# Pacing of the indirect scatter and gather DMAs on the GpSimd queue in a two-layer mixture-of-experts kernel with attention between

A Trainium2 kernel in raw Bass, reviewed for correctness before it was run.

## The reference

~~~python
import numpy as np
import jax
import jax.numpy as jnp
def _softmax(x, axis=-1):
    return jax.nn.softmax(x, axis=axis)
def _gelu(x):
    return jax.nn.gelu(x, approximate=True)
def _silu(x):
    return jax.nn.silu(x)
def _sigmoid(x):
    return jax.nn.sigmoid(x)
def _layernorm(x, axis=-1, eps=1e-05):
    m = jnp.mean(x, axis=axis, keepdims=True)
    v = jnp.var(x, axis=axis, keepdims=True)
    return (x - m) / jnp.sqrt(v + eps)
def _scatter_add(tgt, idx, src, axis=0):
    return tgt.at[idx].add(src)
def _segment_sum(src, seg, n):
    return jax.ops.segment_sum(src, seg, n)
kernel_name = 'mk_macaron_d1_jaxref_r8_c54fbb'
def setup_inputs(seed: int=0):
    np.random.seed(seed)
    _w = jnp.asarray
    def _L0_attn_setup():
        import jax, jax.numpy as jnp
        import numpy as np
        key = jax.random.key(seed)
        ks = jax.random.split(key, 5)
        B, T, D = (4, 512, 128)
        x = jax.random.normal(ks[0], (B, T, D), dtype=jnp.float32)
        Wqkv = jax.random.normal(ks[1], (D, 3 * D), dtype=jnp.float32) * D ** (-0.5)
        bqkv = jax.random.normal(ks[2], (3 * D,), dtype=jnp.float32) * 0.02
        Wout = jax.random.normal(ks[3], (D, D), dtype=jnp.float32) * D ** (-0.5)
        bout = jax.random.normal(ks[4], (D,), dtype=jnp.float32) * 0.02
        return {'x': x, 'Wqkv': Wqkv, 'bqkv': bqkv, 'Wout': Wout, 'bout': bout}
    _L0_attn_in = _L0_attn_setup()
    def _L0_ffn_setup():
        import jax, jax.numpy as jnp
        import numpy as np
        N_EMBD = 128
        NUM_EXPERTS = 8
        TOP_K = 2
        D_FF = 4 * N_EMBD
        B, S = (4, 256)
        key = jax.random.key(seed)
        ks = jax.random.split(key, 7)
        scale = lambda fan_in: 1.0 / np.sqrt(fan_in)
        x = jax.random.normal(ks[0], (B, S, N_EMBD), dtype=jnp.float32)
        W_router = jax.random.normal(ks[1], (N_EMBD, NUM_EXPERTS), dtype=jnp.float32) * scale(N_EMBD)
        b_router = jnp.zeros((NUM_EXPERTS,), dtype=jnp.float32)
        W1 = jax.random.normal(ks[2], (NUM_EXPERTS, N_EMBD, D_FF), dtype=jnp.float32) * scale(N_EMBD)
        b1 = jnp.zeros((NUM_EXPERTS, D_FF), dtype=jnp.float32)
        W2 = jax.random.normal(ks[3], (NUM_EXPERTS, D_FF, N_EMBD), dtype=jnp.float32) * scale(D_FF)
        b2 = jnpp = jnp.zeros((NUM_EXPERTS, N_EMBD), dtype=jnp.float32)
        return {'x': x, 'W_router': W_router, 'b_router': b_router, 'W1': W1, 'b1': b1, 'W2': W2, 'b2': b2}
    _L0_ffn_in = _L0_ffn_setup()
    _d = {'L0_attn_x': _L0_attn_in['x'], 'L0_attn_Wqkv': _L0_attn_in['Wqkv'], 'L0_attn_bqkv': _L0_attn_in['bqkv'], 'L0_attn_Wout': _L0_attn_in['Wout'], 'L0_attn_bout': _L0_attn_in['bout'], 'L0_ffn_W_router': _L0_ffn_in['W_router'], 'L0_ffn_b_router': _L0_ffn_in['b_router'], 'L0_ffn_W1': _L0_ffn_in['W1'], 'L0_ffn_b1': _L0_ffn_in['b1'], 'L0_ffn_W2': _L0_ffn_in['W2'], 'L0_ffn_b2': _L0_ffn_in['b2']}
    _x0 = _d['L0_attn_x']
    _d['L0_attn_x'] = jax.random.normal(jax.random.fold_in(jax.random.key(seed), 1), (4, 512, 128), dtype=_x0.dtype)
    del _x0
    return _d
def reference(L0_attn_x, L0_attn_Wqkv, L0_attn_bqkv, L0_attn_Wout, L0_attn_bout, L0_ffn_W_router, L0_ffn_b_router, L0_ffn_W1, L0_ffn_b1, L0_ffn_W2, L0_ffn_b2):
    def _L0_attn_ref(x, Wqkv, bqkv, Wout, bout):
        import jax, jax.numpy as jnp
        import numpy as np
        qkv = jnp.einsum('btd,de->bte', x, Wqkv) + bqkv
        q, k, v = jnp.split(qkv, 3, axis=-1)
        q = q / jnp.linalg.norm(q, axis=-1, keepdims=True)
        k = k / jnp.linalg.norm(k, axis=-1, keepdims=True)
        kv = jnp.sum(k * v, axis=-2, keepdims=True)
        out = q * kv
        return jnp.einsum('btd,de->bte', out, Wout) + bout
    def _L0_ffn_ref(x, W_router, b_router, W1, b1, W2, b2):
        import jax, jax.numpy as jnp
        import numpy as np
        N_EMBD = 128
        NUM_EXPERTS = 8
        TOP_K = 2
        D_FF = 4 * N_EMBD
        B, S = (4, 256)
        Bv, Sv, D = x.shape
        flat_x = x.reshape(-1, D)
        T = flat_x.shape[0]
        logits = flat_x @ W_router + b_router
        top_vals, top_idx = jax.lax.top_k(logits, TOP_K)
        neg_inf = jnp.full_like(logits, -jnp.inf)
        sparse_logits = neg_inf.at[jnp.arange(T)[:, None], top_idx].set(top_vals)
        router_weights = jax.nn.softmax(sparse_logits, axis=-1)
        final_output = jnp.zeros_like(flat_x)
        for e in range(NUM_EXPERTS):
            expert_mask = jnp.any(top_idx == e, axis=-1)
            h = jax.nn.relu(flat_x @ W1[e] + b1[e])
            y = h @ W2[e] + b2[e]
            w = router_weights[:, e] * expert_mask.astype(x.dtype)
            final_output = final_output + y * w[:, None]
        return final_output.reshape(Bv, Sv, D)
    x = L0_attn_x
    x = x + 0.5 * _L0_ffn_ref(_layernorm(x, axis=-1), L0_ffn_W_router, L0_ffn_b_router, L0_ffn_W1, L0_ffn_b1, L0_ffn_W2, L0_ffn_b2)
    x = x + _L0_attn_ref(_layernorm(x, axis=-1), L0_attn_Wqkv, L0_attn_bqkv, L0_attn_Wout, L0_attn_bout)
    x = x + 0.5 * _L0_ffn_ref(_layernorm(x, axis=-1), L0_ffn_W_router, L0_ffn_b_router, L0_ffn_W1, L0_ffn_b1, L0_ffn_W2, L0_ffn_b2)
    return x
_drawn_inputs = setup_inputs
def setup_inputs(seed=0):
    import zlib
    import numpy as np
    out = dict(_drawn_inputs(seed))
    spreads = {'L0_ffn_b_router': (0.0, 0.1), 'L0_ffn_b1': (0.0, 0.1), 'L0_ffn_b2': (0.0, 0.1)}
    factors = {'L0_attn_bqkv': 2.812}
    for name, (base, spread) in spreads.items():
        noise = np.random.default_rng([zlib.crc32(name.encode()), seed]).standard_normal(out[name].shape)
        drawn = base * np.exp(spread * noise) if base else spread * noise
        out[name] = jnp.asarray(drawn.astype(out[name].dtype))
    for name, factor in factors.items():
        out[name] = (out[name] * factor).astype(out[name].dtype)
    return out
~~~

## The kernel before

This version passed the check below.

Parts that the change does not touch are left out, as marked.

~~~python
from contextlib import ExitStack
import concourse.bass as bass
from concourse import mybir
P = 128
F32 = mybir.dt.float32
F16 = mybir.dt.float16
I32 = mybir.dt.int32
ALU = mybir.AluOpType
ACT = mybir.ActivationFunctionType
AX_X = mybir.AxisListType.X
EPS = 1e-5
W1_SCALE = 16.0
W2_SCALE = 64.0
FAR = -3.0e38
OFFSET = 0.5
UNITS = [(0, (0,)), (0, (1, 2)), (0, (3,)), (1, (0,)), (1, (1,)), (1, (2,)), (1, (3,))]
def macaron(nc, x, w_qkv, b_qkv, w_out, b_out, w_router, b_router, w1, b1, w2, b2, out):
    BATCH, SEQ, D = x.shape
    E, _, FF = w1.shape
    CH = FF // P
    TB = SEQ // P
    NT = BATCH * TB
    LAYERS = 2
    GROUP = TB * D
    AHEAD = 2
    assert D == P
    U = len(UNITS)
    tiles = [E + (2 * SEQ * len(bs) - E) // P for _, bs in UNITS]
    first = [sum(tiles[:u]) for u in range(U + 1)]
    MAXT = max(tiles)
    KMAX = max(len(bs) for _, bs in UNITS) * TB
    unit_of = {(l, b): u for u, (l, bs) in enumerate(UNITS) for b in bs}
    units_in = [sum(l == k for l, _ in UNITS) for k in range(LAYERS)]
    ROUTE_LEN, PICK_LEN, ATT_LEN = 11, 7, 27
# ... lines 35 to 38 left out
    for u in range(1, U):
        begin[u] = begin[u - 1] + 2 * tiles[u - 1]
    GAP = 18
    att = {}
    for l, bs in UNITS[:units_in[0]]:
        u = unit_of[(0, bs[0])]
        done = begin[u] + 2 * tiles[u] + 4
        for n, b in enumerate(bs):
            att[b] = max(done + GAP + 14 * n, att[b - 1] + 14 if b else 0)
    route1 = {b: att[b] + ATT_LEN for b in range(BATCH)}
# ... lines 49 to 57 left out
    for u in range(units_in[0], U):
        for n, b in enumerate(UNITS[u][1]):
            final[b] = max(begin[u] + 2 * tiles[u] + 4 + GAP + 8 * n, spread + 2, final[b - 1] + 5 if b else 0)
    share0 = pick[units_in[0] - 1] + PICK_LEN
    share1 = spread
    TICKS = max(final.values()) + 8
    up_at = {begin[u] + 2 * j: (u, j) for u in range(U) for j in range(tiles[u])}
    down_at = {begin[u] + 2 * j + 2 * AHEAD + 1: (u, j) for u in range(U) for j in range(tiles[u])}
    def due(n, starts, k):
        return [i for i, t in starts.items() if n - t == k]
    x_v = x.rearrange("b (p j) d -> b p j d", j=TB)
    out_v = out.rearrange("b (p j) d -> b p j d", j=TB)
    ROOMS = 2
    room_tiles = [max(tiles[u] for u in range(U) if u % ROOMS == r) for r in range(ROOMS)]
    x_rows = [nc.dram_tensor(f"x_rows{r}", (room_tiles[r] * P, 2 * D), F16, kind="Internal").ap() for r in range(ROOMS)]
    y_rows = [nc.dram_tensor(f"y_rows{u}", (tiles[u] * P, D), F32, kind="Internal").ap() for u in range(U)]
    with ExitStack() as ctx:
        def sb(name, shape, dt=F32):
            return ctx.enter_context(nc.sbuf_tensor(name, shape, dt))
        def sem(name):
            return ctx.enter_context(nc.semaphore(name))
        bank = [ctx.enter_context(nc.psum_tensor(f"bank{i}", [P, 512], F32)) for i in range(8)]
# ... lines 80 to 117 left out
        xn = sb("xn", [P, 2, TB, D])
        x_s = sb("x_s", [P, NT, 2, D], F16)
        xnT = sb("xnT", [P, 2, GROUP])
        lg = sb("lg", [P, NT, E])
# ... lines 122 to 135 left out
        eid_f = sb("eid_f", [P, MAXT])
        slot_i = sb("slot_i", [P, LAYERS, 2, NT], I32)
        eid = sb("eid", [P, U, MAXT], I32)
        dlt = sb("dlt", [P, LAYERS, NT])
# ... lines 140 to 146 left out
        assert E * FF >= 8 * GROUP
        b1_row = pairs[0:1, 0:E * FF]
        part, kxv, v_sb, res_b = (pairs[:, 2 * k * GROUP:2 * (k + 1) * GROUP].rearrange("p (b t d) -> p b t d", b=2, t=TB)
                                  for k in range(4))
        k_sq = sb("k_sq", [P, 2 * TB, D])
        wout_b = sb("wout_b", [P, 2, D])
        kv_sum = sb("kv_sum", [P, BATCH])
        a_mv = sb("a_mv", [P, NT, 2])
        a_stats = sb("a_stats", [P, NT, 6])
        a_sq = sb("a_sq", [P, 3, NT])
        a_root = sb("a_root", [P, 3, NT])
        a_rstd = sb("a_rstd", [P, 3, NT])
        a_level = sb("a_level", [P, NT])
        a_shift = sb("a_shift", [P, NT])
        assert E * FF >= 8 * GROUP and E * CH * D >= 2 * BATCH * GROUP
        w1_room = w1_raw[:, :, :].rearrange("p e f -> p (e f)")
        w2_room = w2_raw[:, :, :, :].rearrange("p e c d -> p (e c d)")
        a_xn = w1_room[:, 0:2 * GROUP].rearrange("p (b t d) -> p b t d", b=2, t=TB)
        a_xT = w1_room[:, 2 * GROUP:4 * GROUP].rearrange("p (b n) -> p b n", b=2)
        q32 = w1_room[:, 4 * GROUP:6 * GROUP].rearrange("p (b n) -> p b n", b=2)
        q_sq = w1_room[:, 6 * GROUP:8 * GROUP].rearrange("p (b n) -> p b n", b=2)
        back = w2_room[:, 0:2 * BATCH * GROUP].rearrange("p (b c t d) -> p b c t d", b=BATCH, c=2, t=TB)
        x_in = [sem(f"x_in{b}") for b in range(BATCH)]
        wr_in = sem("wr_in")
        b1_in = sem("b1_in")
        qkv_in = sem("qkv_in")
        wo_in = sem("wo_in")
        b2_in = sem("b2_in")
        w1_in = [sem(f"w1_in{e}") for e in range(E)]
        w2_in = [sem(f"w2_in{e}") for e in range(E)]
        consts = sem("consts")
        blank = sem("blank")
        x_blank = [sem(f"x_blank{r}") for r in range(ROOMS)]
        wr_ps = sem("wr_ps")
        wr_ok = sem("wr_ok")
        qkv_ps = sem("qkv_ps")
        qkv_ok = sem("qkv_ok")
        w1_ps = sem("w1_ps")
        w1_hi = sem("w1_hi")
        w1_lo = sem("w1_lo")
        w2_hi = sem("w2_hi")
        w2_lo = sem("w2_lo")
        b2_hi = sem("b2_hi")
        b2_ok = sem("b2_ok")
        r_var = sem("r_var")
        r_dev = sem("r_dev")
        r_s = sem("r_s")
        r_xn = sem("r_xn")
        r_hi = sem("r_hi")
        r_lo = sem("r_lo")
        r_T = sem("r_T")
        r_xT = sem("r_xT")
        r_lg = sem("r_lg")
        r_lgc = sem("r_lgc")
        r_mask = sem("r_mask")
        r_dlt = sem("r_dlt")
        r_pre = sem("r_pre")
        r_base = sem("r_base")
        r_slot = sem("r_slot")
        r_eid = sem("r_eid")
        r_ex = sem("r_ex")
        s_done = [sem(f"s_done{u}") for u in range(U)]
        CHUNK = 5
        x_ld = [[sem(f"x_ld{i}_{c}") for c in range((MAXT + CHUNK - 1) // CHUNK)] for i in range(3)]
        e_up = sem("e_up")
        e_hi = sem("e_hi")
        e_lo = sem("e_lo")
        e_down = sem("e_down")
        e_y = sem("e_y")
        y_st = [sem(f"y_st{u}") for u in range(U)]
        c_got = [sem(f"c_got{b}") for b in range(BATCH)]
        c_part = sem("c_part")
        c_done = sem("c_done")
        a_var = sem("a_var")
        a_dev = sem("a_dev")
        a_s = sem("a_s")
        a_rb = sem("a_rb")
        a_n = sem("a_n")
        a_T = sem("a_T")
        a_xTc = sem("a_xTc")
        a_kvm = sem("a_kvm")
        a_q = sem("a_q")
        a_v = sem("a_v")
        a_kxv = sem("a_kxv")
        a_kk = sem("a_kk")
        a_rk = sem("a_rk")
        a_qe = sem("a_qe")
        a_p = sem("a_p")
        a_sum = sem("a_sum")
        a_rq = sem("a_rq")
        a_w = sem("a_w")
        a_y = sem("a_y")
        a_res = sem("a_res")
        chain = sem("chain")
        out_st = sem("out_st")
        def order(l, b):
            return l * BATCH + b
        def cols(l, b):
            return slice(order(l, b) * TB, order(l, b) * TB + TB)
        def span(u):
            bs = UNITS[u][1]
            return slice(bs[0] * TB, (bs[-1] + 1) * TB)
        def chunks(u):
            return [(k, min(k + CHUNK, tiles[u])) for k in range(0, tiles[u], CHUNK)]
        def stores(u):
            return (tiles[u] + 1) // 2
        block = ctx.enter_context(nc.Block())
        @block.sync
        def _(sp):
            def row(ap):
                return ap.rearrange("(a n) -> a n", a=1)
            sp.dma_start(res[:, 0:TB, :], x_v[0]).then_inc(x_in[0], 16)
            sp.dma_start(wr[:, :], w_router).then_inc(wr_in, 16)
            sp.dma_start(br_row[:, :], row(b_router)).then_inc(wr_in, 16)
            sp.dma_start(b1_row[:, :], b1.rearrange("(a e) f -> a (e f)", a=1)).then_inc(b1_in, 16)
            for e in range(E):
                sp.dma_start(w1_raw[:, e, :], w1[e]).then_inc(w1_in[e], 16)
                sp.dma_start(w2_raw[:, e, :, :], w2[e].rearrange("(c p) d -> p c d", p=P)).then_inc(w2_in[e], 16)
                if e < ROOMS:
                    if e == 0:
                        sp.wait_ge(blank, 1)
                    sp.dma_start(x_rows[e].rearrange("(p j) d -> p (j d)", p=P),
                                 y_sb[0][:, 0:room_tiles[e], :].rearrange("p j d -> p (j d)").bitcast(F16)).then_inc(x_blank[e], 16)
                if e in (0, 1, 2):
                    b = e + 1
                    sp.dma_start(res[:, b * TB:(b + 1) * TB, :], x_v[b]).then_inc(x_in[b], 16)
                if e == 1:
                    for half in (0, 32):
                        sp.dma_start(b2_raw[half:half + 1, :], b2.rearrange("(a e) d -> a (e d)", a=1)).then_inc(b2_in, 16)
            sp.dma_start(wqkv[:, :], w_qkv).then_inc(qkv_in, 16)
            sp.dma_start(bqkv_row[:, :], row(b_qkv)).then_inc(qkv_in, 16)
            sp.dma_start(wout[:, :], w_out).then_inc(wo_in, 16)
            sp.dma_start(b_o[:, :], row(b_out).to_broadcast((P, D))).then_inc(wo_in, 16)
            def load_sorted(u):
                sp.wait_ge(s_done[u], 16 * 2 * TB * len(UNITS[u][1]))
                if u >= 3:
                    sp.wait_ge(e_up, first[u - 2])
                for c, (k, m) in enumerate(chunks(u)):
                    sp.dma_start_transpose(xT[u % 3][:, :, k * P:m * P], x_rows[u % ROOMS][k * P:m * P, :]).then_inc(x_ld[u % 3][c], 16)
            def store_rows(u, k, m):
                sp.wait_ge(e_y, first[u] + m)
                sp.dma_start(y_rows[u][k * P:m * P, :].rearrange("(j p) d -> p j d", p=P), y_sb[u % 2][:, k:m, :]).then_inc(y_st[u], 16)
            def store_out(b):
                sp.wait_ge(c_done, order(1, b) + 1)
                sp.dma_start(out_v[b], res[:, b * TB:(b + 1) * TB, :]).then_inc(out_st, 16)
            for n in range(TICKS):
                for u in due(n, begin, -2):
                    load_sorted(u)
                if n in down_at:
                    u, j = down_at[n]
                    if j % 2 or j == tiles[u] - 1:
                        store_rows(u, j - j % 2, j + 1)
                for b in due(n, final, 5):
                    store_out(b)
            sp.wait_ge(out_st, 16 * BATCH)
        @block.gpsimd
        def _(pool):
            g = nc.gpsimd
            g.memset(ident[:, :], 0.0).then_inc(consts, 1)
            g.memset(ones16[:, :], 1.0).then_inc(consts, 1)
            g.memset(ones[:, :], 1.0).then_inc(consts, 1)
            g.memset(ones_e[:, :, :], 1.0).then_inc(consts, 1)
            g.memset(lift[:, :], 1.0 / (D * OFFSET)).then_inc(consts, 1)
            g.memset(pick2[:, :], 0.0).then_inc(consts, 1)
            g.memset(b2_s[:, :, :], 0.0).then_inc(consts, 1)
            pool.wait_ge(consts, 7)
            g.affine_select(out=ident[:, :], in_=ident[:, :], compare_op=ALU.not_equal, fill=1.0, base=0,
                            pattern=[[-1, P]], channel_multiplier=1).then_inc(consts, 1)
            pool.wait_ge(consts, 8)
            g.tensor_scalar(centre[:, :], ident[:, :], -1.0 / D, None, ALU.add).then_inc(consts, 1)
            g.affine_select(out=before16[:, :], in_=ones16[:, :], compare_op=ALU.is_gt, fill=0.0, base=0,
                            pattern=[[1, P]], channel_multiplier=-1).then_inc(consts, 1)
            g.affine_select(out=before_e[:, :, :], in_=ones_e[:, :, :], compare_op=ALU.is_gt, fill=0.0, base=0,
                            pattern=[[1, E], [-1, E]], channel_multiplier=0).then_inc(consts, 1)
            g.iota(iota_tile[:, :], [[1, MAXT]], base=0, channel_multiplier=0,
                   allow_small_or_imprecise_dtypes=True).then_inc(consts, 1)
            g.iota(prio[:, :], [[-1, E]], base=E, channel_multiplier=0,
                   allow_small_or_imprecise_dtypes=True).then_inc(consts, 1)
            g.iota(steps[:, :], [[P, KMAX]], base=0, channel_multiplier=0,
                   allow_small_or_imprecise_dtypes=True).then_inc(consts, 1)
            pool.wait_ge(consts, 14)
            g.memset(steps[:, 0:1], -1.0).then_inc(consts, 1)
            pool.wait_ge(consts, 15)
            g.memset(pick2[0:1, :], W1_SCALE * W2_SCALE / 16.0).then_inc(consts, 1)
            pool.wait_ge(consts, 16)
            g.memset(pick2[32:33, :], W1_SCALE * W2_SCALE / 16.0).then_inc(consts, 1)
            def scatter(u):
                l, bs = UNITS[u]
                pool.wait_ge(r_lo, order(l, bs[-1]) + 1)
                pool.wait_ge(r_slot, u + 1)
                if u < ROOMS:
                    pool.wait_ge(x_blank[u], 16)
                else:
                    for c in range(len(chunks(u - ROOMS))):
                        pool.wait_ge(x_ld[(u - ROOMS) % 3][c], 16 * ((u - ROOMS) // 3 + 1))
                for t in range(bs[0] * TB, (bs[-1] + 1) * TB):
                    for c in range(2):
                        g.indirect_dma_start(x_rows[u % ROOMS], bass.IndirectOffsetOnAxis(ap=slot_i[:, l, c, t:t + 1], axis=0),
                                             x_s[:, t, :, :].rearrange("p h d -> p (h d)"), None,
                                             bounds_check=tiles[u] * P - 1, oob_is_err=False).then_inc(s_done[u], 16)
            def gather(u):
                l, bs = UNITS[u]
                pool.wait_ge(y_st[u], 16 * stores(u))
                for b in bs:
                    if l:
                        pool.wait_ge(c_done, order(0, b) + 1)
                    else:
                        pool.wait_ge(w2_lo, E)
                    for t in range(TB):
                        for c in range(2):
                            g.indirect_dma_start(back[:, b, c, t, :], None, y_rows[u],
                                                 bass.IndirectOffsetOnAxis(ap=slot_i[:, l, c, b * TB + t:b * TB + t + 1], axis=0)
                                                 ).then_inc(c_got[b], 16)
            for n in range(TICKS):
                for u in due(n, pick, PICK_LEN):
                    scatter(u)
                for u in range(U):
                    if n == begin[u] + 2 * tiles[u] + 5:
                        gather(u)
        @block.scalar
        def _(act):
            s = nc.scalar
            def weight_up_hi(e):
                act.wait_ge(w1_ps, e + 1)
                s.activation(w1_s[:, e, 0, :], (ps_b, ps_c)[e % 2][:, :], ACT.Copy, scale=W1_SCALE).then_inc(w1_hi, 1)
            def weight_down_hi(e):
                act.wait_ge(w2_in[e], 16)
                s.activation(w2_s[:, e, :, 0, :], w2_raw[:, e, :, :], ACT.Copy, scale=W2_SCALE).then_inc(w2_hi, 1)
            def fold_router():
                act.wait_ge(wr_ps, 1)
                s.activation(wr_c[:, :], ps_d[:, 0:E], ACT.Copy).then_inc(wr_ok, 1)
            def fold_qkv():
                act.wait_ge(qkv_ps, 1)
                s.activation(wqkv_c[:, :], ps_a[:, 0:3 * D], ACT.Copy).then_inc(qkv_ok, 1)
            def split_b2():
                act.wait_ge(b2_in, 32)
                act.wait_ge(consts, 17)
                s.activation(b2_s[0:1, :, :].rearrange("p e d -> p (e d)"), b2_raw[0:1, :], ACT.Copy, scale=16.0).then_inc(b2_hi, 1)
                s.activation(b2_s[32:33, :, :].rearrange("p e d -> p (e d)"), b2_raw[32:33, :], ACT.Copy, scale=16.0).then_inc(b2_hi, 1)
            def route_root(l, b):
                act.wait_ge(r_var, order(l, b) + 1)
                s.activation(root[:, cols(l, b)], sq[:, cols(l, b)], ACT.Sqrt).then_inc(r_dev, 1)
            def route_norm(l, b, t):
                i = order(l, b)
                if t == 0:
                    act.wait_ge(r_s, i + 1)
                    if i >= 2:
                        act.wait_ge(r_T, i - 1)
                        act.wait_ge(r_lo, i - 1)
                for k in (t, t + 1):
                    r = s.activation(xn[:, i % 2, k, :], res[:, b * TB + k, :], ACT.Identity,
                                     scale=rstd[:, i * TB + k:i * TB + k + 1], bias=shift[:, i * TB + k:i * TB + k + 1])
                if t:
                    r.then_inc(r_xn, 1)
            def route_hi(l, b):
                i = order(l, b)
                act.wait_ge(r_xn, i + 1)
                if l:
                    act.wait_ge(s_done[unit_of[(0, b)]], 16 * 2 * TB * len(UNITS[unit_of[(0, b)]][1]))
                s.activation(x_s[:, b * TB:(b + 1) * TB, 0, :], xn[:, i % 2, :, :], ACT.Copy).then_inc(r_hi, 1)
            def route_xT(l, b):
                i = order(l, b)
                act.wait_ge(r_T, i + 1)
                if i >= 2:
                    act.wait_ge(r_lg, i - 1)
                s.activation(xnT[:, i % 2, :], ps_d[:, :], ACT.Copy).then_inc(r_xT, 1)
            def shares(l):
                act.wait_ge(r_dlt, sum(units_in[:l + 1]))
                s.activation(ex[:, l, :], dlt[:, l, :], ACT.Exp).then_inc(r_ex, 1)
            def hidden(u, j):
                q = first[u] + j
                act.wait_ge(e_up, q + 1)
                if q >= 3:
                    act.wait_ge(e_down, q - 2)
                s.activation(h_s[:, q % 3, 0, :], up_ps[q % 3][:, :], ACT.Relu).then_inc(e_hi, 1)
            def expert_out(u, j):
                q = first[u] + j
                act.wait_ge(e_down, q + 1)
                if u == 0:
                    for r in range(ROOMS):
                        act.wait_ge(x_blank[r], 16)
                if u >= 2:
                    act.wait_ge(y_st[u - 2], 16 * stores(u - 2))
                s.activation(y_sb[u % 2][:, j, :], down_ps[:, 0:D], ACT.Copy, scale=1.0 / (W1_SCALE * W2_SCALE)).then_inc(e_y, 1)
            def att_root(b):
                act.wait_ge(a_var, b + 1)
                s.activation(a_root[:, 0, b * TB:(b + 1) * TB], a_sq[:, 0, b * TB:(b + 1) * TB], ACT.Sqrt).then_inc(a_dev, 1)
            def att_norm(b, t):
                if t == 0:
                    act.wait_ge(a_s, b + 1)
                    if b >= 2:
                        act.wait_ge(a_T, b - 1)
                    else:
                        act.wait_ge(w1_ps, E)
                for k in (t, t + 1):
                    i = b * TB + k
                    r = s.activation(a_xn[:, b % 2, k, :], res[:, i, :], ACT.Identity,
                                     scale=a_rstd[:, 0, i:i + 1], bias=a_shift[:, i:i + 1])
                if t:
                    r.then_inc(a_n, 1)
            def att_xT(b):
                act.wait_ge(a_T, b + 1)
                if b >= 2:
                    act.wait_ge(a_q, b - 1)
                s.activation(a_xT[:, b % 2, :], ps_a[:, :], ACT.Copy).then_inc(a_xTc, 1)
            def att_v(b, h):
                act.wait_ge(a_kvm, 2 * b + h + 1)
                if b >= 2:
                    act.wait_ge(a_kxv, 2 * (b - 2) + h + 1)
                s.activation(v_sb[:, b % 2, 2 * h:2 * h + 2, :],
                             (ps_b, ps_c)[h][:, :].rearrange("p (t n) -> p t n", t=2)[:, :, D:2 * D], ACT.Copy).then_inc(a_v, 1)
            def att_kk(b, h):
                if b >= 2:
                    act.wait_ge(a_kk, 2 * b - 2)
                for t in (2 * h, 2 * h + 1):
                    act.wait_ge(a_kxv, 2 * b + h + 1)
                    r = s.activation(k_sq[:, (b % 2) * TB + t, :], (ps_b, ps_c)[h][:, (t % 2) * 2 * D:(t % 2) * 2 * D + D], ACT.Square,
                                     accum_out=a_sq[:, 1, b * TB + t:b * TB + t + 1])
                r.then_inc(a_kk, 1)
            def att_rk(b):
                act.wait_ge(a_kk, 2 * b + 2)
                s.activation(a_root[:, 1, b * TB:(b + 1) * TB], a_sq[:, 1, b * TB:(b + 1) * TB], ACT.Sqrt).then_inc(a_rk, 1)
            def att_q(b):
                act.wait_ge(a_q, b + 1)
                if b >= 2:
                    act.wait_ge(a_y, b - 1)
                s.activation(q32[:, b % 2, :], ps_a[:, :], ACT.Copy).then_inc(a_qe, 1)
            def att_qq(b):
                s.activation(q_sq[:, b % 2, :], ps_a[:, :], ACT.Square).then_inc(a_qe, 1)
            def att_rq(b):
                act.wait_ge(a_sum, b + 1)
                s.activation(a_root[:, 2, b * TB:(b + 1) * TB], ps_b[:, 0:TB], ACT.Sqrt).then_inc(a_rq, 1)
            fold_router()
            for n in range(TICKS):
                for l, starts in ((0, route0), (1, route1)):
                    for b in due(n, starts, 3):
                        route_root(l, b)
                    for b in due(n, starts, 5):
                        route_norm(l, b, 0)
                    for b in due(n, starts, 6):
                        route_norm(l, b, 2)
                    for b in due(n, starts, 7):
                        route_hi(l, b)
                    for b in due(n, starts, 8):
                        route_xT(l, b)
                for e in due(n, weight_at, 1):
                    weight_up_hi(e)
                    weight_down_hi(e)
                    if e == 1:
                        split_b2()
                    if e == E - 1:
                        fold_qkv()
                for b in due(n, att, 8):
                    att_root(b)
                for b in due(n, att, 10):
                    att_norm(b, 0)
                for b in due(n, att, 11):
                    att_norm(b, 2)
                for b in due(n, att, 13):
                    att_xT(b)
                for b in due(n, att, 15):
                    att_v(b, 0)
                for b in due(n, att, 16):
                    att_v(b, 1)
                for b in due(n, att, 17):
                    att_q(b)
                for b in due(n, att, 18):
                    att_qq(b)
                    att_kk(b, 0)
                for b in due(n, att, 19):
                    att_kk(b, 1)
                for b in due(n, att, 20):
                    att_rk(b)
                for b in due(n, att, 22):
                    att_rq(b)
                if n == share0:
                    shares(0)
                if n == share1:
                    shares(1)
                if n in up_at:
                    hidden(*up_at[n])
                if n in down_at:
                    expert_out(*down_at[n])
        @block.vector
        def _(dve):
            v = nc.vector
            count = [0]
            def link(ins):
                count[0] += 1
                ins.then_inc(chain, 1)
                dve.wait_ge(chain, count[0])
            def weight_up_lo(e):
                dve.wait_ge(w1_hi, e + 1)
                v.scalar_tensor_tensor(out=w1_s[:, e, 1, :], in0=(ps_b, ps_c)[e % 2][:, :], scalar=W1_SCALE, in1=w1_s[:, e, 0, :],
                                       op0=ALU.mult, op1=ALU.subtract).then_inc(w1_lo, 1)
            def weight_down_lo(e):
                dve.wait_ge(w2_hi, e + 1)
                v.scalar_tensor_tensor(out=w2_s[:, e, :, 1, :], in0=w2_raw[:, e, :, :], scalar=W2_SCALE, in1=w2_s[:, e, :, 0, :],
                                       op0=ALU.mult, op1=ALU.subtract).then_inc(w2_lo, 1)
            def split_b2():
                dve.wait_ge(b2_hi, 2)
                lo = b2_s[32:33, :, :].rearrange("p e d -> p (e d)")
                v.scalar_tensor_tensor(out=lo, in0=b2_raw[32:33, :], scalar=16.0, in1=lo, op0=ALU.mult, op1=ALU.subtract).then_inc(b2_ok, 1)
            def route_stats(l, b):
                if l == 0:
                    dve.wait_ge(x_in[b], 16)
# ... lines 553 to 556 left out
            def route_var(l, b):
# ... lines 558 to 560 left out
                link(r)
                v.tensor_scalar(sq[:, cols(l, b)], mv[:, cols(l, b), 1], EPS, None, ALU.add).then_inc(r_var, 1)
            def route_scale(l, b):
                c = cols(l, b)
# ... lines 565 to 569 left out
            def route_lo(l, b):
                i = order(l, b)
                tt = slice(b * TB, (b + 1) * TB)
                dve.wait_ge(r_hi, i + 1)
                v.tensor_tensor(x_s[:, tt, 1, :], xn[:, i % 2, :, :], x_s[:, tt, 0, :], ALU.subtract).then_inc(r_lo, 1)
            def route_logits(l, b):
                dve.wait_ge(r_lg, order(l, b) + 1)
                v.tensor_copy(lg[:, b * TB:(b + 1) * TB, :], ps_d[:, 0:TB * E].rearrange("p (t e) -> p t e", e=E)).then_inc(r_lgc, 1)
            def choose(u, c):
                l, bs = UNITS[u]
                tt = span(u)
                N = len(bs) * TB
                pri = prio[:, :].unsqueeze(1).to_broadcast((P, N, E))
                if c == 0:
                    dve.wait_ge(r_lgc, order(l, bs[-1]) + 1)
                else:
                    link(v.scalar_tensor_tensor(out=lg[:, tt, :], in0=oh[:, 0, tt, :], scalar=FAR, in1=lg[:, tt, :],
# ... lines 587 to 592 left out
            def choose_end(u):
                l, bs = UNITS[u]
                tt = span(u)
                if u:
# ... lines 597 to 599 left out
            def place(u):
                l, bs = UNITS[u]
                tt = span(u)
                N = len(bs) * TB
# ... lines 604 to 612 left out
            def place_slots(u):
                l, bs = UNITS[u]
                tt = span(u)
                N = len(bs) * TB
                dve.wait_ge(r_base, u + 1)
                link(v.tensor_tensor(t5[:, :, tt, :], oh[:, :, tt, :], base[:, tt, :].unsqueeze(1).to_broadcast((P, 2, N, E)), ALU.mult))
                link(v.tensor_reduce(slot_f[:, :, tt], t5[:, :, tt, :], AX_X, ALU.add))
                v.tensor_copy(slot_i[:, l, :, tt], slot_f[:, :, tt]).then_inc(r_slot, 1)
            def place_experts(u):
                n = tiles[u]
                link(v.tensor_tensor(t3[0:1, 0:n, :], iota_tile[0:1, 0:n].unsqueeze(2).to_broadcast((1, n, E - 1)),
                                     start_t[0:1, 1:E].unsqueeze(1).to_broadcast((1, n, E - 1)), ALU.is_ge))
                link(v.tensor_reduce(eid_f[0:1, 0:n], t3[0:1, 0:n, :], AX_X, ALU.add))
                v.tensor_copy(eid[0:1, u, 0:n], eid_f[0:1, 0:n]).then_inc(r_eid, 1)
            def weights(l):
                dve.wait_ge(r_ex, l + 1)
                link(v.tensor_scalar(den[:, :], ex[:, l, :], 1.0, None, ALU.add))
                link(v.reciprocal(den[:, :], den[:, :]))
                v.tensor_scalar(wgt[:, l, 0, :], den[:, :], 0.5, None, ALU.mult)
                link(v.scalar_tensor_tensor(out=wgt[:, l, 1, :], in0=den[:, :], scalar=0.5, in1=ex[:, l, :],
                                            op0=ALU.mult, op1=ALU.mult))
# ... lines 634 to 638 left out
            def combine_first(l, b, h):
                i = order(l, b)
                if h == 0:
                    dve.wait_ge(c_got[b], 16 * 2 * TB * (l + 1))
                for t in (2 * h, 2 * h + 1):
                    k = b * TB + t
# ... lines 645 to 663 left out
            def att_var(b):
# ... lines 665 to 667 left out
                link(r)
                v.tensor_scalar(a_sq[:, 0, c], a_mv[:, c, 1], EPS, None, ALU.add).then_inc(a_var, 1)
            def att_scale(b):
                c = slice(b * TB, (b + 1) * TB)
# ... lines 672 to 692 left out
            def att_weight(b):
# ... lines 694 to 697 left out
                v.reciprocal(a_rstd[:, 2, b * TB:(b + 1) * TB], a_root[:, 2, b * TB:(b + 1) * TB])
                v.tensor_scalar(wout_b[:, b % 2, :], wout[:, :], kv_sum[:, b:b + 1], None, ALU.mult).then_inc(a_w, 1)
            def att_out(b, h):
                if h == 0:
# ... lines 702 to 775 left out
        def _(pe):
            mm = nc.tensor.matmul
            def fold_router():
                pe.wait_ge(consts, 17)
                pe.wait_ge(wr_in, 32)
                mm(ps_d[:, 0:E], centre[:, :], wr[:, :], start=True, stop=False)
                mm(ps_d[:, 0:E], lift[0:1, :], br_row[0:1, :], start=False, stop=True).then_inc(wr_ps, 1)
            def fold_up(e):
                pe.wait_ge(w1_in[e], 16)
# ... lines 785 to 788 left out
                o = (ps_b, ps_c)[e % 2]
                mm(o[:, :], centre[:, :], w1_raw[:, e, :], start=True, stop=False)
                mm(o[:, :], lift[0:1, :], b1_row[0:1, e * FF:(e + 1) * FF], start=False, stop=True).then_inc(w1_ps, 1)
            def fold_qkv():
                pe.wait_ge(qkv_in, 32)
                mm(ps_a[:, 0:3 * D], centre[:, :], wqkv[:, :], start=True, stop=False)
                mm(ps_a[:, 0:3 * D], lift[0:1, :], bqkv_row[0:1, :], start=False, stop=True).then_inc(qkv_ps, 1)
            def route_turn(l, b):
                i = order(l, b)
# ... lines 798 to 814 left out
            def count_up(u):
                N = len(UNITS[u][1]) * TB
                pe.wait_ge(r_mask, u + 1)
                m = mask16[:, span(u), :].rearrange("p t e -> p (t e)")
                o = ps_d[:, 64:64 + (N + 1) * E]
                mm(o[:, 0:N * E], before16[:, :], m, start=True, stop=False, skip_group_check=True)
                for k in range(1, N + 1):
                    r = mm(o[:, k * E:(N + 1) * E], ones16[:, :], m[:, 0:(N + 1 - k) * E], start=False, stop=(k == N), skip_group_check=True)
                r.then_inc(r_pre, 1)
            def load_experts(u):
                pe.wait_ge(r_eid, u + 1)
                out_e = []
                for j in range(0, tiles[u], 8):
                    out_e += nc.values_load_multi_w_load_instructions(
                        eid[0:1, u, j:min(j + 8, tiles[u])], engines=(mybir.EngineType.PE,), min_val=0, max_val=E - 1,
                        skip_runtime_bounds_check_because="an expert is a count of at most E - 1 starts")[1]
                return out_e
            def product_up(u, j, e):
# ... lines 833 to 840 left out
                for c in range(CH):
                    o = up_ps[q % 3][:, c * P:(c + 1) * P]
                    w = [w1_s[:, bass.ds(e, 1), h, c * P:(c + 1) * P].rearrange("p a f -> p (a f)") for h in range(2)]
                    mm(o, w[0], x_hi, start=True, stop=False)
                    mm(o, w[0], x_lo, start=False, stop=False)
                    r = mm(o, w[1], x_hi, start=False, stop=True)
                r.then_inc(e_up, 1)
            def product_down(u, j, e):
# ... lines 849 to 855 left out
                o = down_ps[:, 0:D]
                mm(o, pick2[:, :], b2_s[:, bass.ds(e, 1), :].rearrange("p a d -> p (a d)"), start=True, stop=False)
                for c in range(CH):
                    for h in range(2):
                        w = w2_s[:, bass.ds(e, 1), c, h, :].rearrange("p a d -> p (a d)")
                        mm(o, h_s[:, q % 3, 0, c * P:(c + 1) * P], w, start=False, stop=False)
                pe.wait_ge(e_lo, q + 1)
                for c in range(CH):
                    w = w2_s[:, bass.ds(e, 1), c, 0, :].rearrange("p a d -> p (a d)")
                    r = mm(o, h_s[:, q % 3, 1, c * P:(c + 1) * P], w, start=False, stop=(c == CH - 1))
                r.then_inc(e_down, 1)
            def att_turn(b):
# ... lines 868 to 935 left out
_INS = ['L0_attn_x', 'L0_attn_Wqkv', 'L0_attn_bqkv', 'L0_attn_Wout', 'L0_attn_bout', 'L0_ffn_W_router',
        'L0_ffn_b_router', 'L0_ffn_W1', 'L0_ffn_b1', 'L0_ffn_W2', 'L0_ffn_b2']
def kernel(**inputs):
# ... lines 939 to 941 left out
    from concourse.bass_utils import run_bass_kernel_spmd as _run
    nc = _bacc.Bacc("TRN2", target_bir_lowering=False, num_devices=1)
    arrays, args = {}, []
    for name in _INS:
        a = _np.ascontiguousarray(inputs[name])
        arrays[f"in_{name}"] = a
        args.append(nc.dram_tensor(f"in_{name}", a.shape, _mybir.dt.from_np(a.dtype), kind="ExternalInput").ap())
    args.append(nc.dram_tensor("out_0", inputs['L0_attn_x'].shape, _mybir.dt.float32, kind="ExternalOutput").ap())
# ... lines 950 to 953 left out
~~~

## The change

The change bounds how many indirect DMAs the GpSimd queue has outstanding while token rows are scattered into expert order and expert outputs are gathered back. From the third transfer of a group on, GpSimd waits on that group's own completion semaphore before it issues another, so that about two transfers are in flight at a time. The scatter's nested loops over token tile and choice become one loop over a running index. Addresses, issue order and the total counts seen by the consumers stay as they were.

~~~diff
--- before.py
+++ after.py
@@ -338,13 +338,15 @@
                     pool.wait_ge(x_blank[u], 16)
                 else:
                     for c in range(len(chunks(u - ROOMS))):
                         pool.wait_ge(x_ld[(u - ROOMS) % 3][c], 16 * ((u - ROOMS) // 3 + 1))
-                for t in range(bs[0] * TB, (bs[-1] + 1) * TB):
-                    for c in range(2):
-                        g.indirect_dma_start(x_rows[u % ROOMS], bass.IndirectOffsetOnAxis(ap=slot_i[:, l, c, t:t + 1], axis=0),
-                                             x_s[:, t, :, :].rearrange("p h d -> p (h d)"), None,
-                                             bounds_check=tiles[u] * P - 1, oob_is_err=False).then_inc(s_done[u], 16)
+                for k in range(2 * TB * len(bs)):
+                    t, c = bs[0] * TB + k // 2, k % 2
+                    if k >= 2:
+                        pool.wait_ge(s_done[u], 16 * (k - 1))
+                    g.indirect_dma_start(x_rows[u % ROOMS], bass.IndirectOffsetOnAxis(ap=slot_i[:, l, c, t:t + 1], axis=0),
+                                         x_s[:, t, :, :].rearrange("p h d -> p (h d)"), None,
+                                         bounds_check=tiles[u] * P - 1, oob_is_err=False).then_inc(s_done[u], 16)
             def gather(u):
                 l, bs = UNITS[u]
                 pool.wait_ge(y_st[u], 16 * stores(u))
                 for b in bs:
@@ -353,8 +355,10 @@
                     else:
                         pool.wait_ge(w2_lo, E)
                     for t in range(TB):
                         for c in range(2):
+                            if 2 * t + c >= 2:
+                                pool.wait_ge(c_got[b], 16 * (2 * TB * l + 2 * t + c - 1))
                             g.indirect_dma_start(back[:, b, c, t, :], None, y_rows[u],
                                                  bass.IndirectOffsetOnAxis(ap=slot_i[:, l, c, b * TB + t:b * TB + t + 1], axis=0)
                                                  ).then_inc(c_got[b], 16)
             for n in range(TICKS):
~~~

## The check

The check is the build for the chip, then a run in the instruction-level simulator with its race detector on. The run must end, and the outputs must be finite and agree with the reference within bounds. The ways it can end:

A. it passes
B. a data race: two accesses to the same memory (SBUF, PSUM or DRAM) that nothing orders, a PSUM bank conflict among them
C. a semaphore race: a wait that different increments can meet, or an increment or clear that is not ordered with a wait and can change what the wait sees
D. deadlock or hang: instructions wait on each other for ever, whether the build finds the cycle, the simulator stops, or the run times out
E. NaN or inf turns up in an output or on the way
F. wrong values: finite, but they differ from the reference by more than the check allows
G. a read of memory that was never written or still holds another tile's data, or an access out of bounds
H. the build refuses the kernel: no space, an operand or instruction that the hardware rules do not allow, or a check of the builder such as low-precision accumulation
I. the chip stops the program with an error

## The review, before the run

**Index rewrite in `scatter`.** `t, c = bs[0] * TB + k // 2, k % 2` for `k` in `range(2 * TB * len(bs))` visits the same (t, c) pairs in the same order. With TB = 4 that is 8 DMAs for a one-batch unit and 16 for unit 1, which holds batches 1 and 2. Operands, `bounds_check` and dtypes are unchanged. Safe.

**Totals against consumers.** `load_sorted` waits `16 * 2 * TB * len(UNITS[u][1])`, which is 128 or 256 and equals everything posted on `s_done[u]`. `route_hi` for layer 1 waits on the same full count. `combine_first` waits `16 * 2 * TB * (l + 1)` on `c_got[b]`, 128 then 256, again the full count at that time. Safe.

**Layer carry-over on `c_got[b]`.** The layer-1 base of `2 * TB * l` = 8 transfers is right. Layer 0's eight are complete before layer 1 issues, because `pool.wait_ge(c_done, order(0, b) + 1)` follows the vector engine's full-count wait. The first new layer-1 wait is 16 * 9 = 144, with 10 transfers issued in all. Safe as a count.

**Deadlock.** Each new wait asks for fewer increments than have already been issued: 16(k-1) against 16k. It depends only on GpSimd's own DMAs, whose inputs were waited for earlier. GpSimd is held longer, but later work on other engines only waits for it, so no cycle appears.

**Data hazards.** `x_rows` reuse is still guarded by `x_blank` or `x_ld`. `x_s` is guarded by `r_lo`, and `slot_i` by `r_slot`. `y_rows` is read after `y_st[u]` reaches its total, and `back` is guarded by `w2_lo` or `c_done`. The new waits only add order. PSUM, numerics and initialisation are untouched.

**The new waits themselves.** This is the place that deserves the least trust. In `scatter`, `pool.wait_ge(s_done[u], 16 * (k - 1))` runs after k DMAs have been issued on that one semaphore.

- At k = 2, DMAs 0 and 1 are both outstanding and the wait is for 16. DMA 0 can meet it, DMA 1 can meet it, or a mixture of their partial increments can.
- At k = 3 the wait is 32 with 48 possible. At k = 7 it is 96 with 112 possible. In unit 1, k = 15 waits 224 with 240 possible.
- `gather` repeats this. At l = 0, t = 1, c = 0 it waits 16 on `c_got[b]` with two DMAs issued.

The Trainium skill's "DMA: Bandwidth & Descriptors" says a transfer's increments come from up to 16 DMA engines that finish independently. It adds that one queue does not order completions, and that two in-flight DMAs sharing a semaphore can satisfy a threshold early. An intermediate value therefore does not identify which DMA has landed.

No data consumer relies on these intermediate values, so the throttle would be harmless to results. A race detector judging whether a wait is met by a determined set of increments would still object.

The rest of the kernel avoids this form. `x_in`, `w1_in` and `w2_in` have one semaphore per transfer, `x_ld` has one per chunk, and `y_st`, `s_done` and `c_got` were waited on only at full totals. The shared `wr_in`, `qkv_in` and `b2_in` are waited at 32 after exactly two DMAs. Nothing in the passing version shows that a partial wait on a shared DMA semaphore is accepted. Waiting for `16 * k` would be determinate, as would two alternating semaphores.

The remaining way to pass is that the detector treats transfers on one GpSimd queue as completing in order. In that case 16(k-1) would mean DMAs 0 to k-2.

Chances: A 0.23, B 0.03, C 0.68, D 0.02, E 0.00, F 0.01, G 0.01, H 0.01, I 0.01.

Forecast: C

## The result

The version failed with a semaphore race.

~~~text
SemaphoreRace: Pool (I-284) waits for semaphore $157 s_done0 >= 16, which can be met by Pool (I-278) (incremented it to 16) and also by Pool (I-281) (incremented it to 32): on hardware the wait may pass after either.
~~~

## The repair

A later version passed the same check. Against the failing version:

~~~diff
--- before.py
+++ after.py
@@ -199,28 +199,28 @@
         r_lg = sem("r_lg")
         r_lgc = sem("r_lgc")
         r_mask = sem("r_mask")
         r_dlt = sem("r_dlt")
         r_pre = sem("r_pre")
         r_base = sem("r_base")
         r_slot = sem("r_slot")
         r_eid = sem("r_eid")
         r_ex = sem("r_ex")
-        s_done = [sem(f"s_done{u}") for u in range(U)]
+        s_done = [[sem(f"s_done{u}_{c}") for c in range(2)] for u in range(U)]
         CHUNK = 5
         x_ld = [[sem(f"x_ld{i}_{c}") for c in range((MAXT + CHUNK - 1) // CHUNK)] for i in range(3)]
         e_up = sem("e_up")
         e_hi = sem("e_hi")
         e_lo = sem("e_lo")
         e_down = sem("e_down")
         e_y = sem("e_y")
         y_st = [sem(f"y_st{u}") for u in range(U)]
-        c_got = [sem(f"c_got{b}") for b in range(BATCH)]
+        c_got = [[sem(f"c_got{b}_{c}") for c in range(2)] for b in range(BATCH)]
         c_part = sem("c_part")
         c_done = sem("c_done")
         a_var = sem("a_var")
         a_dev = sem("a_dev")
         a_s = sem("a_s")
         a_rb = sem("a_rb")
         a_n = sem("a_n")
         a_T = sem("a_T")
         a_xTc = sem("a_xTc")
@@ -272,19 +272,20 @@
                     sp.dma_start(res[:, b * TB:(b + 1) * TB, :], x_v[b]).then_inc(x_in[b], 16)
                 if e == 1:
                     for half in (0, 32):
                         sp.dma_start(b2_raw[half:half + 1, :], b2.rearrange("(a e) d -> a (e d)", a=1)).then_inc(b2_in, 16)
             sp.dma_start(wqkv[:, :], w_qkv).then_inc(qkv_in, 16)
             sp.dma_start(bqkv_row[:, :], row(b_qkv)).then_inc(qkv_in, 16)
             sp.dma_start(wout[:, :], w_out).then_inc(wo_in, 16)
             sp.dma_start(b_o[:, :], row(b_out).to_broadcast((P, D))).then_inc(wo_in, 16)
             def load_sorted(u):
-                sp.wait_ge(s_done[u], 16 * 2 * TB * len(UNITS[u][1]))
+                for c in range(2):
+                    sp.wait_ge(s_done[u][c], 16 * TB * len(UNITS[u][1]))
                 if u >= 3:
                     sp.wait_ge(e_up, first[u - 2])
                 for c, (k, m) in enumerate(chunks(u)):
                     sp.dma_start_transpose(xT[u % 3][:, :, k * P:m * P], x_rows[u % ROOMS][k * P:m * P, :]).then_inc(x_ld[u % 3][c], 16)
             def store_rows(u, k, m):
                 sp.wait_ge(e_y, first[u] + m)
                 sp.dma_start(y_rows[u][k * P:m * P, :].rearrange("(j p) d -> p j d", p=P), y_sb[u % 2][:, k:m, :]).then_inc(y_st[u], 16)
             def store_out(b):
                 sp.wait_ge(c_done, order(1, b) + 1)
@@ -333,40 +334,41 @@
             def scatter(u):
                 l, bs = UNITS[u]
                 pool.wait_ge(r_lo, order(l, bs[-1]) + 1)
                 pool.wait_ge(r_slot, u + 1)
                 if u < ROOMS:
                     pool.wait_ge(x_blank[u], 16)
                 else:
                     for c in range(len(chunks(u - ROOMS))):
                         pool.wait_ge(x_ld[(u - ROOMS) % 3][c], 16 * ((u - ROOMS) // 3 + 1))
-                for k in range(2 * TB * len(bs)):
-                    t, c = bs[0] * TB + k // 2, k % 2
-                    if k >= 2:
-                        pool.wait_ge(s_done[u], 16 * (k - 1))
-                    g.indirect_dma_start(x_rows[u % ROOMS], bass.IndirectOffsetOnAxis(ap=slot_i[:, l, c, t:t + 1], axis=0),
-                                         x_s[:, t, :, :].rearrange("p h d -> p (h d)"), None,
-                                         bounds_check=tiles[u] * P - 1, oob_is_err=False).then_inc(s_done[u], 16)
+                for k in range(TB * len(bs)):
+                    t = bs[0] * TB + k
+                    for c in range(2):
+                        if k:
+                            pool.wait_ge(s_done[u][c], 16 * k)
+                        g.indirect_dma_start(x_rows[u % ROOMS], bass.IndirectOffsetOnAxis(ap=slot_i[:, l, c, t:t + 1], axis=0),
+                                             x_s[:, t, :, :].rearrange("p h d -> p (h d)"), None,
+                                             bounds_check=tiles[u] * P - 1, oob_is_err=False).then_inc(s_done[u][c], 16)
             def gather(u):
                 l, bs = UNITS[u]
                 pool.wait_ge(y_st[u], 16 * stores(u))
                 for b in bs:
                     if l:
                         pool.wait_ge(c_done, order(0, b) + 1)
                     else:
                         pool.wait_ge(w2_lo, E)
                     for t in range(TB):
                         for c in range(2):
-                            if 2 * t + c >= 2:
-                                pool.wait_ge(c_got[b], 16 * (2 * TB * l + 2 * t + c - 1))
+                            if t:
+                                pool.wait_ge(c_got[b][c], 16 * (TB * l + t))
                             g.indirect_dma_start(back[:, b, c, t, :], None, y_rows[u],
                                                  bass.IndirectOffsetOnAxis(ap=slot_i[:, l, c, b * TB + t:b * TB + t + 1], axis=0)
-                                                 ).then_inc(c_got[b], 16)
+                                                 ).then_inc(c_got[b][c], 16)
             for n in range(TICKS):
                 for u in due(n, pick, PICK_LEN):
                     scatter(u)
                 for u in range(U):
                     if n == begin[u] + 2 * tiles[u] + 5:
                         gather(u)
         @block.scalar
         def _(act):
             s = nc.scalar
@@ -400,19 +402,20 @@
                 for k in (t, t + 1):
                     r = s.activation(xn[:, i % 2, k, :], res[:, b * TB + k, :], ACT.Identity,
                                      scale=rstd[:, i * TB + k:i * TB + k + 1], bias=shift[:, i * TB + k:i * TB + k + 1])
                 if t:
                     r.then_inc(r_xn, 1)
             def route_hi(l, b):
                 i = order(l, b)
                 act.wait_ge(r_xn, i + 1)
                 if l:
-                    act.wait_ge(s_done[unit_of[(0, b)]], 16 * 2 * TB * len(UNITS[unit_of[(0, b)]][1]))
+                    for c in range(2):
+                        act.wait_ge(s_done[unit_of[(0, b)]][c], 16 * TB * len(UNITS[unit_of[(0, b)]][1]))
                 s.activation(x_s[:, b * TB:(b + 1) * TB, 0, :], xn[:, i % 2, :, :], ACT.Copy).then_inc(r_hi, 1)
             def route_xT(l, b):
                 i = order(l, b)
                 act.wait_ge(r_T, i + 1)
                 if i >= 2:
                     act.wait_ge(r_lg, i - 1)
                 s.activation(xnT[:, i % 2, :], ps_d[:, :], ACT.Copy).then_inc(r_xT, 1)
             def shares(l):
                 act.wait_ge(r_dlt, sum(units_in[:l + 1]))
@@ -637,19 +640,20 @@
                                             op0=ALU.mult, op1=ALU.mult))
             def residual(u, j):
                 q = first[u] + j
                 dve.wait_ge(e_hi, q + 1)
                 v.scalar_tensor_tensor(out=h_s[:, q % 3, 1, :], in0=up_ps[q % 3][:, :], scalar=0.0, in1=h_s[:, q % 3, 0, :],
                                        op0=ALU.max, op1=ALU.subtract).then_inc(e_lo, 1)
             def combine_first(l, b, h):
                 i = order(l, b)
                 if h == 0:
-                    dve.wait_ge(c_got[b], 16 * 2 * TB * (l + 1))
+                    for c in range(2):
+                        dve.wait_ge(c_got[b][c], 16 * TB * (l + 1))
                 for t in (2 * h, 2 * h + 1):
                     k = b * TB + t
                     r = v.scalar_tensor_tensor(out=part[:, i % 2, t, :], in0=back[:, b, 0, t, :], scalar=wgt[:, l, 0, k:k + 1],
                                                in1=res[:, k, :], op0=ALU.mult, op1=ALU.add)
                 if h:
                     r.then_inc(c_part, 1)
             def combine_second(l, b, h):
                 i = order(l, b)
                 if h == 0:
~~~

## Why

**The fault.** The changed `scatter` posts every transfer of a unit on one semaphore and waits for less than has been issued:

`pool.wait_ge(s_done[u], 16 * (k - 1))`

Before trip k, k transfers have been issued on `s_done[u]`, so up to 16k increments can arrive. The wait asks for 16(k-1). It was meant to say that all but the newest transfer are done, which holds only if transfers complete in issue order.

**How the message comes about.** Take unit 0, which holds one batch, so k runs from 0 to 7.

- k = 0 and k = 1 issue two transfers with no wait, both ending in `.then_inc(s_done[u], 16)`.
- k = 2 waits for `s_done[0]` at 16 * (2 - 1) = 16.

No other wait on `s_done0` asks for 16: the later trips ask for 32 up to 96, and the consumers ask for 128. So the reported wait is trip k = 2. Only the transfers of k = 0 and k = 1 come before it on that semaphore, so they are the two increments named. In the simulated run one took the semaphore to 16 and the other to 32. Nothing orders their completions, so either could meet the wait, which is what the tool says.

`gather` has the same form. At l = 0, t = 1, c = 0 it waits on `c_got[b]` for 16 with two transfers issued. The message names only `s_done0`, so no run shows the gather waits being refused by themselves.

**What the repair does.** It gives each choice c its own semaphore: `s_done[u][c]` and `c_got[b][c]`. The waits become

`pool.wait_ge(s_done[u][c], 16 * k)`

`pool.wait_ge(c_got[b][c], 16 * (TB * l + t))`

When each is reached, exactly k, or TB * l + t, transfers have been issued on that semaphore. The wait therefore asks for everything issued on it, and only the completion of all of them can meet it. Each semaphore has at most one transfer in flight, so the two choices of one unit's scatter, or of one batch's gather, together keep at most two.

This is a cure. The threshold now identifies which transfer has finished: the previous one of the same choice.

The new waits in `load_sorted`, `route_hi` and `combine_first` follow from the split. Each old total becomes two halves, for example 128 on one semaphore becomes 64 on each of two. Those waits were at full totals before and were not the fault, but they had to change because the increments moved. Rewriting the scatter loop as k over tiles with an inner c makes k the number of transfers already issued for each choice, which the new wait uses. Addresses, `bounds_check` and data are unchanged.

**Other ways out.** Keeping one semaphore and waiting for `16 * k` would also be determinate, but would leave one transfer in flight (not run). Removing the new waits returns to the earlier version, which passed.

**Not settled.** The runs do not show whether the bound on outstanding transfers gains time or is needed on a chip; the check passed without it. They also do not show whether repairing `scatter` alone would then have failed in `gather`.

## On a chip

The results would probably stay right, because by the code every reader of the moved data waits for the full total and the partial waits only pace the issue. The pacing itself need not hold: the Trainium skill's "DMA: Bandwidth & Descriptors" says up to 16 engines finish a transfer independently and that two transfers sharing a semaphore can fill a count early. More than two transfers could then be unfinished at once, and nothing shown says whether that does harm here.

## The review in hindsight

The review forecast C and named the line. The deciding step was to compare what each wait asks for with what had been issued on the same semaphore: "At k = 2, DMAs 0 and 1 are both outstanding and the wait is for 16." That is the very wait the tool reported.

It also kept two questions apart. Totals, data order and deadlock were checked and found sound, and the deadlock argument used the same inequality, 16(k-1) against 16k, that makes the wait ambiguous.

The remaining doubt, that the checker might treat one GpSimd queue as completing in order, was stated as the way to pass, and the run decided it. Of the two remedies offered, "two alternating semaphores" is in substance what the repair does. The other, waiting for `16 * k`, was put beside it without saying that it leaves only one transfer in flight.

## What to carry to other kernels

When a change adds a wait on a DMA semaphore, count how much has been issued on that semaphore when the wait is reached. If the wait asks for less and nothing orders the completions of those transfers, different transfers can meet it, even when all come from one queue and no data depends on it. To keep N transfers in flight, use N semaphores in rotation and wait on each for everything issued on it so far, then update every consumer that waited on the old total.
